# Renamed width constants for the distance-factor columns, and the vector engine's factor builder that slices with them

A Trainium2 kernel in raw Bass, reviewed for correctness before it was run.

## The reference

~~~python
import numpy as np
import jax
import jax.numpy as jnp
def _softmax(x, axis=-1):
    return jax.nn.softmax(x, axis=axis)
def _gelu(x):
    return jax.nn.gelu(x, approximate=True)
def _silu(x):
    return jax.nn.silu(x)
def _sigmoid(x):
    return jax.nn.sigmoid(x)
def _layernorm(x, axis=-1, eps=1e-05):
    m = jnp.mean(x, axis=axis, keepdims=True)
    v = jnp.var(x, axis=axis, keepdims=True)
    return (x - m) / jnp.sqrt(v + eps)
def _scatter_add(tgt, idx, src, axis=0):
    return tgt.at[idx].add(src)
def _segment_sum(src, seg, n):
    return jax.ops.segment_sum(src, seg, n)
kernel_name = 'mk_adj_ffn_d1_adj_r2_4e2648'
def setup_inputs(seed: int=0):
    np.random.seed(seed)
    _w = jnp.asarray
    def _rec_inputs():
        import jax
        import jax.numpy as jnp
        _gk = jax.random.key(seed)
        x = 7.22e-05 + 1 * jax.random.normal(jax.random.fold_in(_gk, 1), (32, 256, 128), jnp.float32)
        _a = jax.random.bernoulli(jax.random.fold_in(_gk, 2), 0.0625, (32, 256, 256))
        _a = jnp.logical_or(_a, jnp.swapaxes(_a, -1, -2))
        _a = jnp.logical_or(_a, jnp.eye(256, dtype=bool))
        _af = _a.astype(jnp.float32)
        adj = _af
        return (x, adj)
    x, adj = _rec_inputs()
    def _L0_gnn_setup():
        import jax, jax.numpy as jnp
        import numpy as np
        from jax import lax
        DIM = 128
        EPS = 1e-05
        def _bn(h, g, b, m, v):
            scale = g / jnp.sqrt(v + EPS)
            return h * scale[None, :, None] + (b - m * scale)[None, :, None]
        def _conv1d(h, w, pad):
            return lax.conv_general_dilated(h, w, window_strides=(1,), padding=[(pad, pad)], dimension_numbers=('NCH', 'OIH', 'NCH'))
        key = jax.random.key(seed)
        ks = jax.random.split(key, 16)
        bs, n, d = (16, 1024, DIM)
        s = 0.05
        return {'x': jax.random.normal(ks[0], (bs, n, d), jnp.float32), 'mask': jnp.ones((bs, n, n), jnp.float32), 'w_se': jax.random.normal(ks[1], (3, d), jnp.float32) * s, 'b_se': jnp.zeros((3,), jnp.float32), 'conv1_w': jax.random.normal(ks[2], (d, d, 1), jnp.float32) * s, 'bn1_g': jnp.ones((d,), jnp.float32), 'bn1_b': jnp.zeros((d,), jnp.float32), 'bn1_m': jnp.zeros((d,), jnp.float32), 'bn1_v': jnp.ones((d,), jnp.float32), 'conv2_w': jax.random.normal(ks[3], (d, d, 17), jnp.float32) * s, 'bn2_g': jnp.ones((d,), jnp.float32), 'bn2_b': jnp.zeros((d,), jnp.float32), 'bn2_m': jnp.zeros((d,), jnp.float32), 'bn2_v': jnp.ones((d,), jnp.float32), 'w_msg': jax.random.normal(ks[4], (d, d), jnp.float32) * s, 'b_msg': jnp.zeros((d,), jnp.float32), 'w_ih': jax.random.normal(ks[5], (3 * d, 2 * d), jnp.float32) * s, 'b_ih': jnp.zeros((3 * d,), jnp.float32), 'w_hh': jax.random.normal(ks[6], (3 * d, d), jnp.float32) * s, 'b_hh': jnp.zeros((3 * d,), jnp.float32)}
    _L0_gnn_all = _L0_gnn_setup()
    _L0_gnn_in = {k: v for k, v in _L0_gnn_all.items() if k in ('w_se', 'b_se', 'conv1_w', 'bn1_g', 'bn1_b', 'bn1_m', 'bn1_v', 'conv2_w', 'bn2_g', 'bn2_b', 'bn2_m', 'bn2_v', 'w_msg', 'b_msg', 'w_ih', 'b_ih', 'w_hh', 'b_hh')}
    del _L0_gnn_all
    def _L0_ffn_setup():
        import jax, jax.numpy as jnp
        import numpy as np
        B, S, D, E, H, K = (4, 2048, 128, 8, 256, 2)
        key = jax.random.key(seed)
        ks = jax.random.split(key, 6)
        x = jax.random.normal(ks[0], (B, S, D), jnp.float32)
        Wg = jax.random.normal(ks[1], (D, E), jnp.float32) * 0.02
        bg = jnp.zeros((E,), jnp.float32)
        W1 = jax.random.normal(ks[2], (E, D, H), jnp.float32) * 0.02
        b1 = jnp.zeros((E, H), jnp.float32)
        W2 = jax.random.normal(ks[3], (E, H, D), jnp.float32) * 0.02
        b2 = jnp.zeros((E, D), jnp.float32)
        return {'x': x, 'Wg': Wg, 'bg': bg, 'W1': W1, 'b1': b1, 'W2': W2, 'b2': b2}
    _L0_ffn_all = _L0_ffn_setup()
    _L0_ffn_in = {k: v for k, v in _L0_ffn_all.items() if k in ('Wg', 'bg', 'W1', 'b1', 'W2', 'b2')}
    del _L0_ffn_all
    return {'x': x, 'adj': adj, 'L0_gnn_w_se': _L0_gnn_in['w_se'], 'L0_gnn_b_se': _L0_gnn_in['b_se'], 'L0_gnn_conv1_w': _L0_gnn_in['conv1_w'], 'L0_gnn_bn1_g': _L0_gnn_in['bn1_g'], 'L0_gnn_bn1_b': _L0_gnn_in['bn1_b'], 'L0_gnn_bn1_m': _L0_gnn_in['bn1_m'], 'L0_gnn_bn1_v': _L0_gnn_in['bn1_v'], 'L0_gnn_conv2_w': _L0_gnn_in['conv2_w'], 'L0_gnn_bn2_g': _L0_gnn_in['bn2_g'], 'L0_gnn_bn2_b': _L0_gnn_in['bn2_b'], 'L0_gnn_bn2_m': _L0_gnn_in['bn2_m'], 'L0_gnn_bn2_v': _L0_gnn_in['bn2_v'], 'L0_gnn_w_msg': _L0_gnn_in['w_msg'], 'L0_gnn_b_msg': _L0_gnn_in['b_msg'], 'L0_gnn_w_ih': _L0_gnn_in['w_ih'], 'L0_gnn_b_ih': _L0_gnn_in['b_ih'], 'L0_gnn_w_hh': _L0_gnn_in['w_hh'], 'L0_gnn_b_hh': _L0_gnn_in['b_hh'], 'L0_ffn_Wg': _L0_ffn_in['Wg'], 'L0_ffn_bg': _L0_ffn_in['bg'], 'L0_ffn_W1': _L0_ffn_in['W1'], 'L0_ffn_b1': _L0_ffn_in['b1'], 'L0_ffn_W2': _L0_ffn_in['W2'], 'L0_ffn_b2': _L0_ffn_in['b2']}
def reference(x, adj, L0_gnn_w_se, L0_gnn_b_se, L0_gnn_conv1_w, L0_gnn_bn1_g, L0_gnn_bn1_b, L0_gnn_bn1_m, L0_gnn_bn1_v, L0_gnn_conv2_w, L0_gnn_bn2_g, L0_gnn_bn2_b, L0_gnn_bn2_m, L0_gnn_bn2_v, L0_gnn_w_msg, L0_gnn_b_msg, L0_gnn_w_ih, L0_gnn_b_ih, L0_gnn_w_hh, L0_gnn_b_hh, L0_ffn_Wg, L0_ffn_bg, L0_ffn_W1, L0_ffn_b1, L0_ffn_W2, L0_ffn_b2):
    import jax
    import jax.numpy as jnp
    def _L0_gnn_ref(x, mask, w_se, b_se, conv1_w, bn1_g, bn1_b, bn1_m, bn1_v, conv2_w, bn2_g, bn2_b, bn2_m, bn2_v, w_msg, b_msg, w_ih, b_ih, w_hh, b_hh):
        import jax, jax.numpy as jnp
        import numpy as np
        from jax import lax
        DIM = 128
        EPS = 1e-05
        def _bn(h, g, b, m, v):
            scale = g / jnp.sqrt(v + EPS)
            return h * scale[None, :, None] + (b - m * scale)[None, :, None]
        def _conv1d(h, w, pad):
            return lax.conv_general_dilated(h, w, window_strides=(1,), padding=[(pad, pad)], dimension_numbers=('NCH', 'OIH', 'NCH'))
        d = x.shape[-1]
        xc = jnp.transpose(x, (0, 2, 1))
        h = _bn(_conv1d(xc, conv1_w, 0), bn1_g, bn1_b, bn1_m, bn1_v)
        h = jax.nn.relu(h)
        h = _bn(_conv1d(h, conv2_w, 8), bn2_g, bn2_b, bn2_m, bn2_v)
        x_conv = jnp.transpose(jax.nn.relu(h + xc), (0, 2, 1))
        s = x @ w_se.T + b_se
        sq = jnp.sum(s * s, axis=-1)
        dist = sq[:, :, None] + sq[:, None, :] - 2.0 * jnp.einsum('bnd,bmd->bnm', s, s)
        A = jnp.exp(-dist) * mask
        msg = jax.nn.relu(x @ w_msg.T + b_msg)
        x_nmp = jnp.einsum('bnm,bmd->bnd', A, msg)
        x_in = jnp.concatenate([x_conv, x_nmp], axis=-1)
        gi = x_in @ w_ih.T + b_ih
        gh = x @ w_hh.T + b_hh
        gi_r, gi_z, gi_n = (gi[..., :d], gi[..., d:2 * d], gi[..., 2 * d:])
        gh_r, gh_z, gh_n = (gh[..., :d], gh[..., d:2 * d], gh[..., 2 * d:])
        r = jax.nn.sigmoid(gi_r + gh_r)
        z = jax.nn.sigmoid(gi_z + gh_z)
        nn_ = jnp.tanh(gi_n + r * gh_n)
        return (1.0 - z) * nn_ + z * x
    def _L0_ffn_ref(x, Wg, bg, W1, b1, W2, b2):
        import jax, jax.numpy as jnp
        import numpy as np
        B, S, D, E, H, K = (4, 2048, 128, 8, 256, 2)
        Bv, Sv, Dv = x.shape
        gate_scores = x @ Wg + bg
        _, idx = jax.lax.top_k(gate_scores, K)
        mask = jax.nn.one_hot(idx, E, dtype=x.dtype).sum(axis=-2)
        xf = x.reshape(-1, Dv)
        mf = mask.reshape(-1, E)
        h = jax.nn.gelu(jnp.einsum('td,edh->teh', xf, W1) + b1[None], approximate=False)
        y = jnp.einsum('teh,ehd->ted', h, W2) + b2[None]
        out = jnp.einsum('ted,te->td', y, mf)
        return out.reshape(Bv, Sv, Dv)
    x = x + _L0_gnn_ref(_layernorm(x, axis=-1), adj, L0_gnn_w_se, L0_gnn_b_se, L0_gnn_conv1_w, L0_gnn_bn1_g, L0_gnn_bn1_b, L0_gnn_bn1_m, L0_gnn_bn1_v, L0_gnn_conv2_w, L0_gnn_bn2_g, L0_gnn_bn2_b, L0_gnn_bn2_m, L0_gnn_bn2_v, L0_gnn_w_msg, L0_gnn_b_msg, L0_gnn_w_ih, L0_gnn_b_ih, L0_gnn_w_hh, L0_gnn_b_hh)
    x = x + _L0_ffn_ref(_layernorm(x, axis=-1), L0_ffn_Wg, L0_ffn_bg, L0_ffn_W1, L0_ffn_b1, L0_ffn_W2, L0_ffn_b2)
    return x
_drawn_inputs = setup_inputs
def setup_inputs(seed=0):
    import zlib
    import numpy as np
    out = dict(_drawn_inputs(seed))
    spreads = {'L0_gnn_b_se': (0.0, 0.8),
     'L0_gnn_bn1_g': (1.0, 0.6),
     'L0_gnn_bn1_b': (0.0, 0.418),
     'L0_gnn_bn1_m': (0.0, 0.387),
     'L0_gnn_bn1_v': (1.0, 0.6),
     'L0_gnn_bn2_g': (1.0, 0.6),
     'L0_gnn_bn2_b': (0.0, 0.584),
     'L0_gnn_bn2_m': (0.0, 0.564),
     'L0_gnn_bn2_v': (1.0, 0.6),
     'L0_gnn_b_msg': (0.0, 0.1),
     'L0_gnn_b_ih': (0.0, 0.1),
     'L0_gnn_b_hh': (0.0, 0.296),
     'L0_ffn_bg': (0.0, 0.1),
     'L0_ffn_b1': (0.0, 0.544),
     'L0_ffn_b2': (0.0, 0.1)}
    factors = {}
    for name, (base, spread) in spreads.items():
        noise = np.random.default_rng([zlib.crc32(name.encode()), seed]).standard_normal(out[name].shape)
        drawn = base * np.exp(spread * noise) if base else spread * noise
        out[name] = jnp.asarray(drawn.astype(out[name].dtype))
    for name, factor in factors.items():
        out[name] = (out[name] * factor).astype(out[name].dtype)
    return out
~~~

## The kernel before

This version passed the check below.

Parts that the change does not touch are left out, as marked.

~~~python
from contextlib import ExitStack
import concourse.bass as bass
from concourse import mybir
F32 = mybir.dt.float32
F32R = mybir.dt.float32r
U32 = mybir.dt.uint32
I32 = mybir.dt.int32
BF16 = mybir.dt.bfloat16
ALU = mybir.AluOpType
ACT = mybir.ActivationFunctionType
AX = mybir.AxisListType
P = 128
GRAPHS, NODES, D = 32, 256, 128
GP = 2
BLOCK = GP * NODES
TILES = BLOCK // P
MB = NODES // P
BLOCKS = GRAPHS // GP
TAPS, PAD = 17, 8
WIDE = NODES + 2 * PAD
EXPERTS, HID = 8, 256
CH = HID // P
EPS = 1e-5
COORDS = 3
MSG = D + COORDS
C1S, C2S, C4S = COORDS, 2 * COORDS, 4 * COORDS
FACTORS = C4S + 4
RIGHT = 32
(BN1_G, BN1_B, BN1_M, BN1_V, BN2_G, BN2_B, BN2_M, BN2_V, BIH_R, BIH_Z, BIH_N, BHH_R, BHH_Z,
 BHH_N) = range(14)
B1_AT = 14
PICK = CH + 1
NVEC = B1_AT + EXPERTS * PICK
TOKENS = GRAPHS * NODES
CHOICES = 2
ROW = D + 1
REGION = TOKENS + BLOCK
FULL = CHOICES * TOKENS // BLOCK
SLOTS = FULL + EXPERTS
LIST_ROWS = EXPERTS * REGION + (SLOTS - FULL) * BLOCK
RESULT_ROWS = CHOICES * TOKENS + SLOTS * BLOCK
STEPS = TOKENS // BLOCK
CHUNK = 2 * BLOCK
CHUNKS = TOKENS // CHUNK
class Block:
    STEP = 2
    def __init__(self, k, off):
        self.k, self.off = k, off
    def __add__(self, n):
        return type(self)(self.k, self.off + n)
    @property
    def index(self):
        return self.STEP * self.k + self.off
    @property
    def par(self):
        return self.off % 2
    @property
    def half(self):
        return self.STEP // 2 * self.k + self.off // 2
    def known(self, low, high):
        return not isinstance(self.k, int) or low <= self.index < high
class Slot(Block):
    STEP = 4
    @property
    def quad(self):
        return self.off % 4
def build(nc, a, out):
    ctx = ExitStack()
    with ctx:
        def sb(name, shape, dt=F32):
            return ctx.enter_context(nc.sbuf_tensor(name, shape, dt))
        def sem(name):
            return ctx.enter_context(nc.semaphore(name))
        w2c_hi = sb("w2c_hi", [P, TAPS, D], F32R)
        w2c_lo = sb("w2c_lo", [P, TAPS, D], F32R)
        w1c_hi = sb("w1c_hi", [P, D], F32R)
        w1c_lo = sb("w1c_lo", [P, D], F32R)
        wg_hi = sb("wgru_hi", [P, 3, 3 * D], F32R)
        wg_lo = sb("wgru_lo", [P, 3, 3 * D], F32R)
        wmsg = sb("wmsg", [P, MSG])
        wgate = sb("wgate", [P, P])
        wu = sb("wup", [P, EXPERTS, 2, HID], F32R)
        wd = sb("wdown", [P, EXPERTS, 2, CH * D], F32R)
        vec = sb("vec", [P, NVEC])
        bmsg = sb("bmsg", [P, TILES // 2, MSG])
        before = sb("before", [P, P], BF16)
        ones = sb("ones", [P, P], BF16)
        before_f = sb("before_f", [P, P])
        regbase = sb("regbase", [P, EXPERTS])
        steps = sb("steps", [1, STEPS])
        slotnum = sb("slotnum", [1, SLOTS])
        ids = sb("ids", [P, 2, CHOICES, TILES])
        bgate = sb("bgate", [P, TILES * EXPERTS])
        ident = sb("ident", [P, P])
        earlier = sb("earlier", [P, EXPERTS, EXPERTS])
        halfpow = sb("halfpow", [P, 8])
        bnv = sb("bnv", [P, 2])
        bnr = sb("bnr", [P, 2])
        bnt = sb("bnt", [P, 2])
        spare = sb("spare", [P, 1])
        spare_p = sb("spare_p", [P, 1])
        spare_a = sb("spare_a", [P, 1])
        s1 = sb("s1", [P, 1])
        o1 = sb("o1", [P, 1])
        s2 = sb("s2", [P, 1])
        o2 = sb("o2", [P, 1])
        hb = sb("hb", [P, 3])
        STAGE = TAPS * D + 2 * EXPERTS * HID + 9 * D + D
        stage = sb("stage", [P, STAGE])
        at = [0]
        def view(n, dt=F32):
            lo = at[0]
            at[0] += n
            v = stage[:, lo:lo + n]
            return v if dt is F32 else v.bitcast(dt)
        raw_w2c = view(TAPS * D)
        raw_w1c = view(D)
        raw_wg = view(9 * D)
        raw_wu = view(EXPERTS * HID)
        raw_wd = view(EXPERTS * HID)
        at[0] = 0
        rows = view(2 * CHOICES * TILES * ROW).rearrange("p (q c j d) -> p q c j d", q=2, c=CHOICES,
                                                         j=TILES)
        rows_end = at[0]
        assert rows_end <= TAPS * D
        at[0] = TAPS * D + D
        xr = [view(TILES * ROW).rearrange("p (j d) -> p j d", j=TILES) for _ in range(2)]
        last_y = [[view(CHUNK) for _ in range(CHOICES)] for _ in range(2)]
        assert at[0] <= STAGE
        xt = sb("xtok", [P, 2, TILES, D])
        adj = sb("adj", [P, 2, TILES, NODES])
        xT = sb("xT", [P, 2, BLOCK])
        st = sb("st", [P, TILES, 6])
        mv = sb("mv", [P, TILES, 2])
        ve = sb("ve", [P, TILES])
        rs = sb("rs", [P, TILES])
        st2 = sb("st2", [P, TILES, 6])
        mv2 = sb("mv2", [P, TILES, 2])
        ve2 = sb("ve2", [P, TILES])
        rs2 = sb("rs2", [P, TILES])
        xn = sb("xn", [P, TILES, D])
        xnf = sb("xnT", [P, 2, BLOCK])
        xnh = sb("xnT_hi", [P, 2, BLOCK], F32R)
        xnl = sb("xnT_lo", [P, 2, BLOCK], F32R)
        h1f = sb("h1", [P, GP, NODES])
        h1h = sb("h1_hi", [P, 2, GP, WIDE], F32R)
        h1l = sb("h1_lo", [P, 2, GP, WIDE], F32R)
        sq3 = sb("sq3", [P, TILES, COORDS])
        sq = sb("sq", [P, TILES, 1])
        fac = sb("factors", [P, TILES, P], F32R)
        fl = sb("factors_left", [FACTORS, BLOCK], F32R)
        fr = sb("factors_right", [FACTORS, BLOCK], F32R)
        am = sb("am", [P, TILES, NODES])
        ah = sb("a_hi", [P, TILES, NODES], F32R)
        al = sb("a_lo", [P, TILES, NODES], F32R)
        mt = sb("mt", [P, TILES, MSG])
        mf = sb("msg", [P, TILES * D])
        mh = sb("msg_hi", [P, BLOCK], F32R)
        ml = sb("msg_lo", [P, BLOCK], F32R)
        nh = sb("nmp_hi", [P, BLOCK], F32R)
        nl = sb("nmp_lo", [P, BLOCK], F32R)
        ct = sb("ct", [P, BLOCK])
        cf = sb("xconv", [P, BLOCK])
        chh = sb("xconv_hi", [P, BLOCK], F32R)
        cl = sb("xconv_lo", [P, BLOCK], F32R)
        rt = sb("rt", [P, BLOCK])
        zt = sb("zt", [P, BLOCK])
        uu = sb("uu", [P, BLOCK])
        vv = sb("vv", [P, BLOCK])
        nn = sb("nn", [P, BLOCK])
        dd = sb("dd", [P, BLOCK])
        x1 = sb("x1T", [P, BLOCK])
        x1t = sb("x1tok", [P, BLOCK])
        x2c = sb("xn2T", [P, BLOCK])
        gs = sb("gs", [P, TILES, EXPERTS])
        cmp_ = sb("cmp", [P, TILES, EXPERTS, EXPERTS])
        ceq = sb("ceq", [P, TILES, EXPERTS, EXPERTS])
# ... lines 178 to 220 left out
        banks = [ctx.enter_context(nc.psum_tensor(f"bank{n}", [P, BLOCK], F32)) for n in range(8)]
# ... lines 222 to 224 left out
        d_x1 = nc.dram_tensor("kept_x1", [TOKENS, D], F32, kind="Internal").ap()
        d_list = nc.dram_tensor("lists", [LIST_ROWS, ROW], F32, kind="Internal").ap()
        d_y = nc.dram_tensor("results", [RESULT_ROWS, D], F32, kind="Internal").ap()
        def f32(ap):
            return ap.bitcast(F32)
        names = """ld_x0 ld_x1 ld_adj0 ld_adj1 ld_t0 ld_t1 ld_w2c ld_w1 ld_g ld_ff ld_c ld_c2 ld_id st_x1 st_pad st_pad_a
# ... lines 231 to 233 left out
            t_count a_x1t a_rows sc0 sc1 a_xnh a_xnf a_h1 a_h1h a_fl a_fr a_msg a_msgh a_e0 a_e1 a_ah a_nh a_c a_ch a_rt
            a_zt a_u a_nn a_x2 v_xnl v_h1l v_s_hi v_s_sq v_s_lo v_sq v_sq_hi v_sq_lo v_fac v_mt v_ml v_am v_al v_nl v_ct v_cl v_v v_w v_d
            v_e v_g v_x1 v_norm2 v_gs v_cmp v_ceq v_sum v_rank v_mask v_ids v_pos v_sel
            v_row v_place v_base k_tab k_table f_ld0 f_ld1 f_xt f_xh f_xl f_up f_h f_hh f_hl f_down
# ... lines 238 to 386 left out
        def _(e):
# ... lines 388 to 415 left out
            def append(b, c):
                settled(e, ("v_place", "a_rows")[c], b.index + 1, CHOICES * b.index + c)
                for j in range(TILES):
                    e.indirect_dma_start(d_list, bass.IndirectOffsetOnAxis(row_at[:, b.par, c, j:j + 1], 0),
                                         rows[:, b.par, c, j, :], None).then_inc(s[f"sc{b.par}"], 16)
            PIECES = 2
            def split_piece(i):
                if i == 0:
                    e.wait_ge(s["ld_ff"], 32)
                for m, (raw, w) in enumerate(((raw_wu, wu), (raw_wd, wd))):
# ... lines 426 to 429 left out
                    e.tensor_tensor(w[:, part, 1, :], r, f32(w[:, part, 0, :]),
                                    ALU.subtract).then_inc(s["k_ff"], 1)
            root(Block(0, 0))
            e.wait_ge(s["k_bn"], 2)
# ... lines 434 to 446 left out
            def scatter(i):
                seen(e, "f_id", i)
                settled(e, "f_yt", i.index + 1, CHOICES * BLOCKS + i.index)
                for j in range(TILES):
                    e.indirect_dma_start(d_y, bass.IndirectOffsetOnAxis(result_at[:, i.quad, j:j + 1], 0),
                                         yt[i.par][:, j * P:(j + 1) * P], None
                                         ).then_inc(s[f"f_sc{i.par}"], 16)
            slots(e, scatter)
        @blk.scalar
        def _(e):
# ... lines 457 to 493 left out
            def factors(b):
                after(e, "t_fac", b)
                after(e, "t_dist1", b + -1)
                act(fl[:, :], X1[0:FACTORS, :], ACT.Copy, "a_fl")
                act(fr[:, :], X1[RIGHT:RIGHT + FACTORS, :], ACT.Copy, "a_fr")
            def messages(b):
                after(e, "v_mt", b)
# ... lines 501 to 546 left out
                if prev:
                    x1_out(b + -1)
                if nxt:
                    weights_of(b + 1)
                conv2_out(b)
                if nxt:
                    weights_hi(b + 1)
                if prev:
                    norm2_out(b + -1)
                    rows_out(b + -1)
            norm_out(Block(0, 0))
            e.wait_ge(s["ld_w2c"], 16)
            act(w2c_hi[:, :, :].rearrange("p k n -> p (k n)"), raw_w2c, ACT.Copy, "k_g")
            conv1_out(Block(0, 0))
            messages(Block(0, 0))
            factors(Block(0, 0))
            weights_of(Block(0, 0))
            weights_hi(Block(0, 0))
            e.wait_ge(s["ld_g"], 16)
            act(wg_hi[:, :, :].rearrange("p k n -> p (k n)"), raw_wg, ACT.Copy, "k_g")
            for n in range(3):
                body(Block(0, n))
            pairs_loop(e, 3, (BLOCKS - 4) // 2, body)
            body(Block(0, BLOCKS - 1))
            last = Block(0, BLOCKS - 1)
            gru(last)
            x1_out(last)
            norm2_out(last)
            rows_out(last)
            def x_hi(i):
                seen(e, "f_xt", i)
                seen(e, "f_up", i + -2, CH)
                act(qh[i.par], X0[:, :], ACT.Copy, "f_xh")
            def hidden(i):
                for c in range(CH):
                    part = slice(c * BLOCK, (c + 1) * BLOCK)
                    if c == 0:
                        seen(e, "f_b1", i)
                        seen(e, "f_hl", i + -2, CH)
                    e.wait_ge(s["f_up"], CH * i.index + c + 1)
                    act(hf[i.par][:, part], up[i.par][c][:, :], ACT.Gelu, "f_h",
                        bias=b1s[:, i.par, c:c + 1])
                    if c == 0:
                        seen(e, "f_down", i + -2)
                    e.wait_ge(s["f_h"], CH * i.index + c + 1)
                    act(hh[i.par][:, part], hf[i.par][:, part], ACT.Copy, "f_hh")
            def y_out(i):
                seen(e, "f_b2", i)
                seen(e, "f_ty", i + -2)
                seen(e, "f_down", i)
                act(yf[i.par], C2[:, :], ACT.Identity, "f_y", bias=b2s[:, i.par, :])
            def turn(i):
                if i.known(0, SLOTS - 2):
                    x_hi(i + 2)
                if i.known(0, SLOTS - 1):
                    hidden(i + 1)
                y_out(i)
            pad_lists(e, range(EXPERTS // 2, EXPERTS), "st_pad_a")
            act(spare_a[:, :], halfpow[:, 0:1], ACT.Gelu, "k_gelu")
            x_hi(Slot(0, 0))
            x_hi(Slot(0, 1))
            hidden(Slot(0, 0))
            slots(e, turn)
        @blk.vector
        def _(e):
            def tt(o, i, j, op, sig):
                return e.tensor_tensor(o, i, j, op).then_inc(s[sig], 1)
            e.memset(f32(fac[:, :, :]), 1.0).then_inc(s["k_ones"], 1)
            def settled(e, name, b):
                after(e, name, b)
                e.memset(spare[:, :], 0.0)
            def stats(b):
                loaded(e, "ld_x", b)
                after(e, "v_agg", b + -1)
                for j in range(TILES):
                    q = e.bn_stats(st[:, j, :], xt[:, b.par, j, :])
                q.then_inc(s["v_st"], 1)
                settled(e, "v_st", b)
                for j in range(TILES):
                    q = e.bn_aggr(mv[:, j, :], st[:, j, :])
                q.then_inc(s["v_agg"], 1)
                after(e, "v_agg", b)
                after(e, "p_rs", b + -1)
                e.tensor_scalar(ve[:, :], mv[:, :, 1], EPS, None, ALU.add).then_inc(s["v_var"], 1)
            def normalize(b):
                after(e, "p_rs", b)
                after(e, "t_in", b + -1)
                for j in range(TILES):
                    q = e.tensor_scalar(xn[:, j, :], xt[:, b.par, j, :], mv[:, j, 0:1],
                                        rs[:, j:j + 1], ALU.subtract, ALU.mult)
                q.then_inc(s["v_norm"], 1)
            def gru_a(b):
                after(e, "a_u", b)
                after(e, "a_rt", b)
                after(e, "a_nn", b + -1)
                e.scalar_tensor_tensor(out=vv[:, :], in0=rt[:, :], scalar=1.0, in1=uu[:, :],
                                       op0=ALU.add, op1=ALU.mult).then_inc(s["v_v"], 1)
                after(e, "v_v", b)
                after(e, "t_n", b)
                tt(vv[:, :], PI[:, :], vv[:, :], ALU.add, "v_w")
            def gru_d(b):
                after(e, "a_nn", b)
                tt(dd[:, :], xnf[:, b.par], nn[:, :], ALU.subtract, "v_d")
            def gru_b(b):
                after(e, "v_d", b)
                after(e, "a_zt", b)
                e.scalar_tensor_tensor(out=dd[:, :], in0=zt[:, :], scalar=1.0, in1=dd[:, :],
                                       op0=ALU.add, op1=ALU.mult).then_inc(s["v_e"], 1)
                after(e, "v_e", b)
                e.scalar_tensor_tensor(out=dd[:, :], in0=dd[:, :], scalar=0.5, in1=nn[:, :],
                                       op0=ALU.mult, op1=ALU.add).then_inc(s["v_g"], 1)
                after(e, "v_g", b)
                loaded(e, "ld_t", b)
                after(e, "t_x1", b + -1)
                tt(x1[:, :], dd[:, :], xT[:, b.par], ALU.add, "v_x1")
            def nmp_lo(b):
                after(e, "a_nh", b)
                after(e, "t_n", b + -1)
                tt(nl[:, :], PH[:, :], f32(nh[:, :]), ALU.subtract, "v_nl")
            def norm_lo(b):
                after(e, "a_xnh", b)
                after(e, "a_xnf", b)
                after(e, "t_n", b + -2)
                tt(xnl[:, b.par], X0[:, :], f32(xnh[:, b.par]), ALU.subtract, "v_xnl")
            def conv1_lo(b):
                after(e, "a_h1", b)
                after(e, "a_h1h", b)
                after(e, "t_conv2", b + -2)
                tt(h1l[:, b.par, :, PAD:PAD + NODES], h1f[:, :, :],
                   f32(h1h[:, b.par, :, PAD:PAD + NODES]), ALU.subtract, "v_h1l")
            def messages(b):
                after(e, "t_msg", b)
                after(e, "a_msg", b + -1)
                after(e, "v_fac", b + -1)
                half = TILES // 2
                for n, bank in enumerate((PR, X2)):
                    q = e.tensor_tensor(mt[:, n * half:(n + 1) * half, :],
                                        bank[:, 0:half * MSG].rearrange("p (j d) -> p j d", j=half),
                                        bmsg[:, :, :], ALU.add)
                q.then_inc(s["v_mt"], 1)
            def factors(b):
                def left(lo, hi):
                    return fac[:, :, lo:hi]
                def right(lo, hi):
                    return fac[:, :, RIGHT + lo:RIGHT + hi]
                def twice(ap):
                    return f32(ap).unsqueeze(2).broadcast_to([P, TILES, 2, COORDS])
                emb = mt[:, :, D:MSG]
                after(e, "v_mt", b)
                after(e, "t_fac", b + -1)
                e.tensor_copy(right(0, C1S), emb).then_inc(s["v_s_hi"], 1)
                tt(sq3[:, :, :], emb, emb, ALU.mult, "v_s_sq")
                after(e, "v_s_hi", b)
                tt(right(C1S, C2S), emb, f32(right(0, C1S)), ALU.subtract, "v_s_lo")
                e.tensor_scalar(left(0, C2S).rearrange("p j (r c) -> p j r c", r=2),
                                twice(right(0, C1S)), -2.0, None, ALU.mult)
                after(e, "v_s_sq", b)
                e.tensor_reduce(sq[:, :, :], sq3[:, :, :], AX.X, ALU.add).then_inc(s["v_sq"], 1)
                after(e, "v_s_lo", b)
                e.tensor_scalar(left(C2S, C4S).rearrange("p j (r c) -> p j r c", r=2),
                                twice(right(C1S, C2S)), -2.0, None, ALU.mult)
                after(e, "v_sq", b)
                e.tensor_copy(right(C4S + 2, C4S + 3), sq[:, :, :]).then_inc(s["v_sq_hi"], 1)
                e.tensor_copy(right(C2S, C4S), f32(right(0, C2S)))
                after(e, "v_sq_hi", b)
                tt(right(C4S + 3, C4S + 4), sq[:, :, :], f32(right(C4S + 2, C4S + 3)), ALU.subtract, "v_sq_lo")
                after(e, "v_sq_lo", b)
                e.tensor_copy(left(C4S, C4S + 2), f32(right(C4S + 2, C4S + 4))).then_inc(s["v_fac"], 1)
            def messages_lo(b):
                after(e, "a_msg", b)
                after(e, "t_av", b + -1)
                tt(ml[:, :], mf[:, :], f32(mh[:, :]), ALU.subtract, "v_ml")
            def weights(b):
                after(e, "a_e1", b)
                loaded(e, "ld_adj", b)
                tt(am[:, :, :], am[:, :, :], adj[:, b.par], ALU.mult, "v_am")
            def weights_lo(b):
                after(e, "a_ah", b)
                after(e, "t_av", b + -1)
                tt(al[:, :, :], am[:, :, :], f32(ah[:, :, :]), ALU.subtract, "v_al")
            def stats2(b, bank=X0):
                after(e, "t_x1", b)
                for j in range(TILES):
                    q = e.bn_stats(st2[:, j, :], bank[:, j * P:(j + 1) * P])
                q.then_inc(s["v_st2"], 1)
                settled(e, "v_st2", b)
                for j in range(TILES):
                    q = e.bn_aggr(mv2[:, j, :], st2[:, j, :])
                q.then_inc(s["v_agg2"], 1)
                after(e, "v_agg2", b)
                after(e, "p_rs2", b + -1)
                e.tensor_scalar(ve2[:, :], mv2[:, :, 1], EPS, None, ALU.add).then_inc(s["v_rs2"], 1)
            def normalize2(b, bank=X0):
                after(e, "p_rs2", b)
                after(e, "a_x1t", b)
                after(e, "t_x2", b + -1)
                early = isinstance(b.k, int) and b.index < 2
                if b.known(2, BLOCKS):
                    e.wait_ge(s[f"sc{b.par}"], 16 * CHOICES * TILES * b.half)
                elif early:
                    e.wait_ge(s["k_sp_dve"], 2)
                for j in range(TILES):
                    q = e.tensor_scalar(rows[:, b.par, 0, j, 0:D], bank[:, j * P:(j + 1) * P],
                                        mv2[:, j, 0:1], rs2[:, j:j + 1], ALU.subtract, ALU.mult)
                q.then_inc(s["v_norm2"], 1)
                to = rows[:, b.par, :, :, D]
                if early:
                    e.tensor_scalar(to, ids[:, b.par], 0.0, None, ALU.add).then_inc(s["v_ids"], 1)
                else:
                    after(e, "v_ids", b + -2)
                    e.tensor_scalar(to, to, 2.0 * BLOCK, None, ALU.add).then_inc(s["v_ids"], 1)
            def conv2_sum(b):
                after(e, "t_conv2", b)
                after(e, "a_c", b + -1)
                e.scalar_tensor_tensor(out=ct[:, :], in0=C2[:, :], scalar=s2[:, 0:1],
                                       in1=xnf[:, b.par], op0=ALU.mult, op1=ALU.add
                                       ).then_inc(s["v_ct"], 1)
            def conv2_lo(b):
                after(e, "a_c", b)
                after(e, "t_n", b + -1)
                tt(cl[:, :], cf[:, :], f32(chh[:, :]), ALU.subtract, "v_cl")
            def choose(b):
                after(e, "t_gate", b)
                sc = X2[:, :].rearrange("p (j n) -> p j n", j=TILES)[:, :, 0:EXPERTS]
                tt(gs[:, :, :], sc, bgate[:, :].rearrange("p (j n) -> p j n", j=TILES), ALU.add, "v_gs")
            def choose_b(b):
                after(e, "v_gs", b)
                shape = [P, TILES, EXPERTS, EXPERTS]
                other = gs[:, :, :].unsqueeze(2).broadcast_to(shape)
                own = gs[:, :, :].unsqueeze(3).broadcast_to(shape)
                tt(cmp_[:, :, :, :], other, own, ALU.is_gt, "v_cmp")
                tt(ceq[:, :, :, :], other, own, ALU.is_equal, "v_ceq")
                after(e, "v_ceq", b)
                tt(ceq[:, :, :, :], ceq[:, :, :, :],
                   earlier[:, :, :].unsqueeze(1).broadcast_to(shape), ALU.mult, "v_sum")
                e.wait_ge(s["v_sum"], 2 * b.index + 1)
                after(e, "v_cmp", b)
                tt(cmp_[:, :, :, :], cmp_[:, :, :, :], ceq[:, :, :, :], ALU.add, "v_sum")
                e.wait_ge(s["v_sum"], 2 * b.index + 2)
                e.tensor_reduce(rank[:, :, :], cmp_[:, :, :, :], AX.X, ALU.add).then_inc(s["v_rank"], 1)
                after(e, "v_rank", b)
                e.tensor_scalar(mask[:, 0:TILES, :], rank[:, :, :], 1.5, None,
                                ALU.is_lt).then_inc(s["v_mask"], 1)
            def place(b):
                after(e, "t_count", b)
                after(e, "v_base", b + -1)
                after(e, "v_sel", b + -1)
                count = X2[:, 0:(TILES + 1) * EXPERTS].rearrange("p (j n) -> p j n", n=EXPERTS)
                tt(pos[:, :, :], count[:, 0:TILES, :],
                   base[:, :].unsqueeze(1).broadcast_to([P, TILES, EXPERTS]), ALU.add, "v_pos")
                after(e, "v_pos", b)
                tt(base[:, :], base[:, :], count[:, TILES, :], ALU.add, "v_base")
            def place_b(b):
                after(e, "v_pos", b)
                if b.known(2, BLOCKS):
                    e.wait_ge(s[f"sc{b.par}"], 16 * CHOICES * TILES * b.half)
                for c in range(CHOICES):
                    q = e.scalar_tensor_tensor(out=sel[:, c], in0=rank[:, :, :], scalar=float(c),
                                               in1=pos[:, :, :], op0=ALU.is_equal, op1=ALU.mult)
                q.then_inc(s["v_sel"], 1)
                after(e, "v_sel", b)
                e.tensor_reduce(row_f[:, :, :], sel[:, :, :, :], AX.X, ALU.add).then_inc(s["v_row"], 1)
                after(e, "v_row", b)
                e.tensor_copy(row_at[:, b.par], row_f[:, :, :]).then_inc(s["v_place"], 1)
            def body(b):
                prev, nxt = b.known(1, BLOCKS + 1), b.known(0, BLOCKS - 1)
                old = b.known(2, BLOCKS)
                if nxt:
                    stats(b + 1)
                if prev:
                    gru_a(b + -1)
                if nxt:
                    normalize(b + 1)
                if old:
                    choose(b + -2)
                    choose_b(b + -2)
                nmp_lo(b)
                if prev:
                    gru_d(b + -1)
                if old:
                    place(b + -2)
                if nxt:
                    norm_lo(b + 1)
                if prev:
                    gru_b(b + -1)
                if old:
                    place_b(b + -2)
                if nxt:
                    messages(b + 1)
                    factors(b + 1)
                    conv1_lo(b + 1)
                if prev:
                    stats2(b + -1)
                if nxt:
                    messages_lo(b + 1)
                if prev:
                    normalize2(b + -1)
                conv2_sum(b)
                if nxt:
                    weights(b + 1)
                conv2_lo(b)
                if nxt:
                    weights_lo(b + 1)
            stats(Block(0, 0))
            e.wait_ge(s["ld_c"], 48)
            e.tensor_scalar(bnv[:, 0:1], vec[:, BN1_V:BN1_V + 1], EPS, None, ALU.add).then_inc(s["k_bn"], 1)
            e.tensor_scalar(bnv[:, 1:2], vec[:, BN2_V:BN2_V + 1], EPS, None, ALU.add).then_inc(s["k_bn"], 1)
            for n, at_b in enumerate((BHH_R, BHH_Z)):
                tt(hb[:, n:n + 1], vec[:, BIH_R + n:BIH_R + n + 1], vec[:, at_b:at_b + 1], ALU.add, "k_hb")
            e.tensor_copy(hb[:, 2:3], vec[:, BHH_N:BHH_N + 1]).then_inc(s["k_hb"], 1)
            e.wait_ge(s["ld_id"], 16)
            e.wait_ge(s["k_hb"], 3)
            e.tensor_scalar(hb[:, :], hb[:, :], 0.5, None, ALU.mult).then_inc(s["k_hb"], 1)
            normalize(Block(0, 0))
            e.wait_ge(s["k_w1"], 1)
            tt(w1c_lo[:, :], raw_w1c, f32(w1c_hi[:, :]), ALU.subtract, "k_sp_dve")
            e.wait_ge(s["k_bnp"], 1)
            tt(s1[:, :], vec[:, BN1_G:BN1_G + 1], bnr[:, 0:1], ALU.mult, "k_bnr")
            tt(s2[:, :], vec[:, BN2_G:BN2_G + 1], bnr[:, 1:2], ALU.mult, "k_bnr")
            e.wait_ge(s["k_bnr"], 2)
            tt(bnt[:, 0:1], vec[:, BN1_M:BN1_M + 1], s1[:, :], ALU.mult, "k_bnr")
            tt(bnt[:, 1:2], vec[:, BN2_M:BN2_M + 1], s2[:, :], ALU.mult, "k_bnr")
            e.wait_ge(s["k_bnr"], 4)
            tt(o1[:, :], vec[:, BN1_B:BN1_B + 1], bnt[:, 0:1], ALU.subtract, "k_bno")
            tt(o2[:, :], vec[:, BN2_B:BN2_B + 1], bnt[:, 1:2], ALU.subtract, "k_bno")
            norm_lo(Block(0, 0))
            e.wait_ge(s["k_ones"], 1)
# ... lines 874 to 877 left out
            tt(w2c_lo[:, :, :].rearrange("p k n -> p (k n)"), raw_w2c,
               f32(w2c_hi[:, :, :].rearrange("p k n -> p (k n)")), ALU.subtract, "k_sp_dve")
            messages_lo(Block(0, 0))
            weights(Block(0, 0))
            weights_lo(Block(0, 0))
            e.wait_ge(s["k_g"], 2)
            tt(wg_lo[:, :, :].rearrange("p k n -> p (k n)"), raw_wg,
               f32(wg_hi[:, :, :].rearrange("p k n -> p (k n)")), ALU.subtract, "k_sp_dve")
            e.wait_ge(s["ld_c2"], 16 * 8)
            e.tensor_copy(before[:, :], before_f[:, :]).then_inc(s["k_id"], 1)
# ... lines 888 to 911 left out
            e.tensor_copy(end_i[:, :], base[0:1, :]).then_inc(s["k_table"], 1)
            tt(length[:, :], base[0:1, :], regbase[0:1, :], ALU.subtract, "k_tab")
            e.wait_ge(s["k_tab"], 1)
            tt(more[:, :, :], length[:, :].unsqueeze(2).broadcast_to(sizes),
# ... lines 916 to 919 left out
            tt(usedm[:, :, :], used[:, :].unsqueeze(1).broadcast_to([1, EXPERTS, EXPERTS]),
               earlier[0:1, :, :], ALU.mult, "k_tab")
            e.wait_ge(s["k_tab"], 4)
            e.tensor_reduce(first[:, :], usedm[:, :, :], AX.X, ALU.add).then_inc(s["k_tab"], 1)
# ... lines 924 to 930 left out
            e.tensor_reduce(whose[:, :], ind[:, :, :], AX.X, ALU.add).then_inc(s["k_tab"], 1)
            tt(indn[:, :, :], ind[:, :, :], used[:, :].unsqueeze(1).broadcast_to(sizes), ALU.mult,
               "k_tab")
            e.wait_ge(s["k_tab"], 9)
            e.tensor_reduce(gone[:, :], indn[:, :, :], AX.X, ALU.add).then_inc(s["k_tab"], 1)
            e.tensor_scalar(whose_i[:, :], whose[:, :], EXPERTS - 1.0, None, ALU.min
                            ).then_inc(s["k_table"], 1)
            e.wait_ge(s["k_tab"], 10)
            tt(gone[:, :], slotnum[:, :], gone[:, :], ALU.subtract, "k_tab")
            e.tensor_scalar(whose[:, :], whose[:, :], float(REGION), None, ALU.mult
                            ).then_inc(s["k_tab"], 1)
            e.wait_ge(s["k_tab"], 12)
            e.scalar_tensor_tensor(out=start[:, :], in0=gone[:, :], scalar=float(BLOCK),
                                   in1=whose[:, :], op0=ALU.mult, op1=ALU.add).then_inc(s["k_tab"], 1)
            e.wait_ge(s["k_tab"], 13)
            e.tensor_copy(start_i[:, :], start[:, :]).then_inc(s["k_table"], 1)
            e.wait_ge(s["k_table"], 3)
            def x_lo(i):
                seen(e, "f_xh", i)
                seen(e, "f_up", i + -2, CH)
                tt(ql[i.par], X0[:, :], f32(qh[i.par]), ALU.subtract, "f_xl")
            def hidden_lo(i):
                for c in range(CH):
# ... lines 954 to 957 left out
                    tt(hl[i.par][:, part], hf[i.par][:, part], f32(hh[i.par][:, part]),
                       ALU.subtract, "f_hl")
            def whose_slot(i):
                n = e.value_load(whose_i[0:1, bass.ds(i.index, 1)], min_val=0, max_val=EXPERTS - 1)
                return n * PICK + B1_AT
            def pick_b1(i):
                n = whose_slot(i)
                seen(e, "f_h", i + -2, CH)
                e.tensor_scalar(b1s[:, i.par], vec[:, bass.ds(n, CH)], 0.0, None, ALU.add
                                ).then_inc(s["f_b1"], 1)
            def pick_b2(i):
                n = whose_slot(i)
                seen(e, "f_y", i + -2)
                e.tensor_scalar(b2s[:, i.par], vec[:, bass.ds(n + CH, 1)], 0.0, None, ALU.add
                                ).then_inc(s["f_b2"], 1)
            def keep_goes(i):
# ... lines 974 to 976 left out
            def result_rows(i):
# ... lines 978 to 980 left out
                e.tensor_scalar(pad[:, :], goes[:, i.quad], CHOICES * TOKENS - 0.5, padbase[:, 0:1],
                                ALU.is_gt, ALU.mult).then_inc(s["f_isp"], 1)
                seen(e, "f_isp", i)
                if i.known(4, SLOTS):
                    e.wait_ge(s[f"f_sc{i.par}"], 16 * TILES * (i.half - 1))
                tt(result_at[:, i.quad, :], pad[:, :], goes[:, i.quad], ALU.add, "f_id")
                e.tensor_scalar(padbase[:, :], padbase[:, :], float(BLOCK), None, ALU.add
                                ).then_inc(s["f_pb"], 1)
            def y_turned(i):
# ... lines 990 to 1024 left out
        def _(e):
# ... lines 1026 to 1071 left out
            def turn_factors(b):
                after(e, "v_fac", b)
                after(e, "a_h1", b)
                for j in range(TILES):
# ... lines 1076 to 1247 left out
def kernel(**inputs):
# ... lines 1249 to 1264 left out
    arrays = {
# ... lines 1266 to 1277 left out
        "bgate": np.broadcast_to(np.tile(ffn("bg"), TILES), (P, TILES * EXPERTS)),
# ... lines 1279 to 1282 left out
        "regbase": np.broadcast_to(np.arange(EXPERTS, dtype=np.float32) * REGION, (P, EXPERTS)),
        "steps": np.arange(STEPS, dtype=np.float32)[None] * BLOCK,
        "slotnum": np.arange(SLOTS, dtype=np.float32)[None],
        "ids": np.concatenate([token, token + TOKENS], axis=2).astype(np.float32),
        "padding": padding,
# ... lines 1288 to 1290 left out
    aps = {k: nc.dram_tensor(f"in_{k}", x.shape, mybir.dt.from_np(x.dtype), kind="ExternalInput").ap()
           for k, x in arrays.items()}
    out = nc.dram_tensor("out", [TOKENS, D], F32, kind="ExternalOutput").ap()
# ... lines 1294 to 1297 left out
~~~

## The change

The kernel gets the pairwise squared distances of 3-coordinate embeddings from one matmul over 16 factor columns per side, with each value split into a high and a low float32r part. The three width constants (one, two and four times the coordinate count) get descriptive names: `ONCE`, `TWICE` and `FOUR`. `FACTORS` is derived from the new names, and every slice in the vector engine's `factors` uses them. The emitted instructions are meant to stay as they were.

~~~diff
--- before.py
+++ after.py
@@ -22,10 +22,10 @@
 CH = HID // P
 EPS = 1e-5
 COORDS = 3
 MSG = D + COORDS
-C1S, C2S, C4S = COORDS, 2 * COORDS, 4 * COORDS
-FACTORS = C4S + 4
+ONCE, TWICE, FOUR = COORDS, 2 * COORDS, 4 * COORDS
+FACTORS = FOUR + 4
 RIGHT = 32
 (BN1_G, BN1_B, BN1_M, BN1_V, BN2_G, BN2_B, BN2_M, BN2_V, BIH_R, BIH_Z, BIH_N, BHH_R, BHH_Z,
  BHH_N) = range(14)
 B1_AT = 14
@@ -693,26 +693,26 @@
                     return f32(ap).unsqueeze(2).broadcast_to([P, TILES, 2, COORDS])
                 emb = mt[:, :, D:MSG]
                 after(e, "v_mt", b)
                 after(e, "t_fac", b + -1)
-                e.tensor_copy(right(0, C1S), emb).then_inc(s["v_s_hi"], 1)
+                e.tensor_copy(right(0, ONCE), emb).then_inc(s["v_s_hi"], 1)
                 tt(sq3[:, :, :], emb, emb, ALU.mult, "v_s_sq")
                 after(e, "v_s_hi", b)
-                tt(right(C1S, C2S), emb, f32(right(0, C1S)), ALU.subtract, "v_s_lo")
-                e.tensor_scalar(left(0, C2S).rearrange("p j (r c) -> p j r c", r=2),
-                                twice(right(0, C1S)), -2.0, None, ALU.mult)
+                tt(right(ONCE, TWICE), emb, f32(right(0, ONCE)), ALU.subtract, "v_s_lo")
+                e.tensor_scalar(left(0, TWICE).rearrange("p j (r c) -> p j r c", r=2),
+                                twice(right(0, ONCE)), -2.0, None, ALU.mult)
                 after(e, "v_s_sq", b)
                 e.tensor_reduce(sq[:, :, :], sq3[:, :, :], AX.X, ALU.add).then_inc(s["v_sq"], 1)
                 after(e, "v_s_lo", b)
-                e.tensor_scalar(left(C2S, C4S).rearrange("p j (r c) -> p j r c", r=2),
-                                twice(right(C1S, C2S)), -2.0, None, ALU.mult)
+                e.tensor_scalar(left(TWICE, FOUR).rearrange("p j (r c) -> p j r c", r=2),
+                                twice(right(ONCE, TWICE)), -2.0, None, ALU.mult)
                 after(e, "v_sq", b)
-                e.tensor_copy(right(C4S + 2, C4S + 3), sq[:, :, :]).then_inc(s["v_sq_hi"], 1)
-                e.tensor_copy(right(C2S, C4S), f32(right(0, C2S)))
+                e.tensor_copy(right(FOUR + 2, FOUR + 3), sq[:, :, :]).then_inc(s["v_sq_hi"], 1)
+                e.tensor_copy(right(TWICE, FOUR), f32(right(0, TWICE)))
                 after(e, "v_sq_hi", b)
-                tt(right(C4S + 3, C4S + 4), sq[:, :, :], f32(right(C4S + 2, C4S + 3)), ALU.subtract, "v_sq_lo")
+                tt(right(FOUR + 3, FOUR + 4), sq[:, :, :], f32(right(FOUR + 2, FOUR + 3)), ALU.subtract, "v_sq_lo")
                 after(e, "v_sq_lo", b)
-                e.tensor_copy(left(C4S, C4S + 2), f32(right(C4S + 2, C4S + 4))).then_inc(s["v_fac"], 1)
+                e.tensor_copy(left(FOUR, FOUR + 2), f32(right(FOUR + 2, FOUR + 4))).then_inc(s["v_fac"], 1)
             def messages_lo(b):
                 after(e, "a_msg", b)
                 after(e, "t_av", b + -1)
                 tt(ml[:, :], mf[:, :], f32(mh[:, :]), ALU.subtract, "v_ml")
~~~

## The check

The check is the build for the chip, then a run in the instruction-level simulator with its race detector on. The run must end, and the outputs must be finite and agree with the reference within bounds. The ways it can end:

A. it passes
B. a data race: two accesses to the same memory (SBUF, PSUM or DRAM) that nothing orders, a PSUM bank conflict among them
C. a semaphore race: a wait that different increments can meet, or an increment or clear that is not ordered with a wait and can change what the wait sees
D. deadlock or hang: instructions wait on each other for ever, whether the build finds the cycle, the simulator stops, or the run times out
E. NaN or inf turns up in an output or on the way
F. wrong values: finite, but they differ from the reference by more than the check allows
G. a read of memory that was never written or still holds another tile's data, or an access out of bounds
H. the build refuses the kernel: no space, an operand or instruction that the hardware rules do not allow, or a check of the builder such as low-precision accumulation
I. the chip stops the program with an error

## The review, before the run

**What changes.** `C1S, C2S, C4S = COORDS, 2 * COORDS, 4 * COORDS` becomes `ONCE, TWICE, FOUR` with the same right-hand side, so the values stay 3, 6 and 12. `FACTORS = FOUR + 4` stays 16. Every other changed line swaps a name inside a slice. A fault therefore needs a stale use, a name collision, or a swap to the wrong constant.

**Swaps, line by line.**
- `right(0, ONCE)` is columns 32..34 and holds the high part.
- `right(ONCE, TWICE)` is 35..37 and holds the low part.
- `left(0, TWICE)` is 0..5, rearranged with `r=2` into 2×3. This matches `twice(...)`, whose shape is `[P, TILES, 2, COORDS]`.
- `left(TWICE, FOUR)` is 6..11, again 2×3, fed from the low part.
- `right(TWICE, FOUR)` is 38..43, six wide, copied from the six columns of `right(0, TWICE)`.
- `right(FOUR + 2, FOUR + 3)` and `right(FOUR + 3, FOUR + 4)` are 46 and 47, the high and low parts of the squared norm.
- `left(FOUR, FOUR + 2)` is 12..13, copied from 46..47.

Each one matches its old form.

**Algebra.** Left is -2·[h, h, l, l], sq_hi, sq_lo, 1, 1. Right is [h, l, h, l], 1, 1, sq_hi, sq_lo. The product is the row norm plus the column norm minus twice the full dot product. The ones in left 14..15 and right 44..45 come from the initial `e.memset(f32(fac[:, :, :]), 1.0)`, and no slice overwrites them.

**Collisions.** The local function `twice` differs in case from `TWICE`, and Python names are case-sensitive. `ones`, the SBUF tensor, is not `ONCE`. `factors` assigns none of the three names, so the module values are seen. The visible upper-case names (`X0`, `X1`, `X2`, `C2`, `PR`, `PI`, `PH`, `PIECES`, `STAGE`, `RIGHT`) do not clash.

**Stale uses.** No `C1S`, `C2S` or `C4S` remains in the visible text. `C2` is a PSUM bank alias and a different identifier. Scalar's `factors` slices `X1[0:FACTORS, :]` and `X1[RIGHT:RIGHT + FACTORS, :]`, and `fl` and `fr` are allocated `[FACTORS, BLOCK]`; all of these still use 16. The place that deserves the least trust is the omitted text: a leftover old name there would raise a NameError while the kernel is built. The omitted tensor-engine code works on whole `fac` tiles and on `fl`/`fr`, so it has little reason to name the inner splits.

**Ordering.** No wait or increment moved.
- `v_s_hi`, `v_s_sq`, `v_s_lo`, `v_sq`, `v_sq_hi`, `v_sq_lo` and `v_fac` each rise once per block, as before.
- The low part and left 0..5 read the high part after `after(e, "v_s_hi", b)`.
- Left 6..11 and the six-column copy follow `after(e, "v_s_lo", b)`.
- The last copy follows `after(e, "v_sq_lo", b)`, which covers column 47. Column 46 was already covered by `v_sq_hi`.
- Reuse of `fac` is guarded by `after(e, "t_fac", b + -1)`. Reuse of `mt` is guarded by the waits on `a_msg` and `v_fac` of the previous block in `messages`.

**Space, dtypes, numerics.** No tensor shape, bitcast, operand dtype or PSUM bank changes. SBUF use is identical, and so are the rounding and the routing decisions downstream. The earlier version passed, and the instruction stream should be the same one.

Chances: A 97%, B 0.3%, C 0.2%, D 0.2%, E 0.2%, F 0.6%, G 0.2%, H 1.2%, I 0.1%.

Forecast: A

## The result

The version passed the check.

## Why

The change gives three module constants new names and alters nothing else in the printed text. `ONCE, TWICE, FOUR = COORDS, 2 * COORDS, 4 * COORDS` has the old right-hand side, so the values are still 3, 6 and 12. `FACTORS = FOUR + 4` is still 16. The version before the change passed the same check, so the questions are whether each substitution is the right one and whether the names resolve.

**Substitution.** In every changed slice the first old name became `ONCE`, the second `TWICE` and the third `FOUR`. The columns of `fac` per token tile come out as before:

| Columns | Content |
|---|---|
| left 0..5 | -2·high, twice |
| left 6..11 | -2·low, twice |
| left 12..13 | squared norm, high and low |
| left 14..15 | 1 |
| right 32..37 | high, low |
| right 38..43 | high, low again |
| right 44..45 | 1 |
| right 46..47 | squared norm, high and low |

The product of the two sides is the row norm plus the column norm minus twice the dot product, as the reference asks. The ones come from `e.memset(f32(fac[:, :, :]), 1.0)`, and no slice writes over them.

A slip here need not fail at build. Writing `left(0, TWICE)` for `left(TWICE, FOUR)` has the same 2×3 shape. It would put -2·low over -2·high and leave 6..11 at 1. Writing `right(ONCE, FOUR)` for `right(TWICE, FOUR)` would copy six columns into nine, a shape mismatch. Neither slip was made, and neither was run.

**Names.** Python looks up `ONCE`, `TWICE` and `FOUR` at module level, because `factors` assigns none of them and neither, in the printed text, do the functions around it. The nested function `twice` and the tensor `ones` are different identifiers. A constant named `twice` in lower case would have been hidden by that function inside `factors`, and the slice arithmetic would have received a function (not run).

**Left-out lines.** An old name left in code that the build executes would raise a `NameError`. The build succeeded, so no executed line still uses one.

**Ordering.** No wait and no `then_inc` moved:
- `after(e, "v_s_hi", b)` stands before the reads of the high part.
- `after(e, "v_s_lo", b)` stands before left 6..11 and the six-column copy.
- `after(e, "v_sq_hi", b)` stands before the subtraction that reads column 46.
- `after(e, "v_sq_lo", b)` stands before the last copy, which carries `v_fac`.
- `after(e, "t_fac", b + -1)` keeps the next block off `fac` until the tensor engine has read it.

Three writes carry no increment of their own: left 0..5, left 6..11 and right 38..43. Their readers are covered by `v_fac`, which sits on a later instruction of the same engine's queue. This was so before the change too.

**Not settled.** The two instruction streams were not compared instruction by instruction. That they are identical is inferred from the equal values and the unmoved calls. A pass also says nothing about an old name in a line that is never executed.

## On a chip

Nothing shown ran on a chip, for either version, so agreement on real silicon, the float32r splits included, stays open. By the code, the rename adds no new exposure. The Trainium skill's VectorE page reports that a same-engine read straight after a write can be stale without a semaphore, and the factor builder waits on its own semaphores before such reads, as it did before.

## The review in hindsight

The forecast was right. The step that decided it was going through the changed slices one by one, turning each into column numbers and matching it with its old form, with `FACTORS` confirmed at 16. Checking `twice` against `TWICE` closed the closest visible near-collision.

The review put the least trust in the left-out text and named the failure a leftover would cause, a `NameError` during the build. The pass settles that for every executed line.

One small gap is that the ordering part places left 0..5, left 6..11 and right 38..43 after their waits but does not say that these three writes carry no increment. Their readers rely on the later `v_fac`. Since the change does not touch them, the forecast did not depend on it.

## What to carry to other kernels

For a rename of layout constants, compute each old and new slice as column numbers and compare them, since a swap between ranges of equal width can build cleanly and give wrong values. Check the new names against local functions and tensors in every scope that uses them, and search the whole file for the old ones. Before reusing the ordering argument of the earlier passing version, check that values, operands, call order, waits and increments are all unchanged.
